# A change to a kernel

A Trainium2 kernel in Tile for eight cores. Each change is traced through the code before it is run; then its result is given, and at the end why.

## The inputs

From the reference program:

~~~python
kernel_name = 'mk_perceiver_d1_seqx_r4_fdb3e6'
~~~

The reference program's inputs, by name, type and shape, before any split over the cores:

~~~text
x: bfloat16 [2, 64, 1024]
ctx_4096: bfloat16 [2, 1024, 1024]
mask_BxSxS2_ff0: bfloat16 [2, 64, 1024]
L0_xattn_wq: bfloat16 [1024, 4096]
L0_xattn_wk: bfloat16 [1024, 1024]
L0_xattn_wv: bfloat16 [1024, 1024]
L0_xattn_wo: bfloat16 [4096, 1024]
L0_ffn_A: bfloat16 [4, 16, 1024]
L0_ffn_B: bfloat16 [4, 1024, 16]
L0_ffn_Wr: bfloat16 [4, 1024]
~~~

## The kernel

This version passes the check below.

~~~python
import contextlib
import ml_dtypes
import numpy as np
import concourse.bass as bass
from concourse import mybir
BF = mybir.dt.bfloat16
F32 = mybir.dt.float32
ACTF = mybir.ActivationFunctionType
ALU = mybir.AluOpType
GROUPS = [list(range(8))]
EPS = 1e-5
BIG = 3.0e38
def input_shard_spec():
    c = ("core_a", "core_b", "hbm")
    return {
        "ctx_4096": (None, c, None),
        "L0_xattn_wq": (None, c),
        "L0_xattn_wo": (c, None),
    }
def _tables():
    bf = ml_dtypes.bfloat16
    inv = 1.0 / 10000.0 ** (np.arange(0, 128, 2, dtype=np.float32) / np.float32(128))
    pos = np.arange(1024, dtype=np.float32)
    ang = (pos[:, None] * inv[None, :].astype(np.float32)).astype(np.float32).astype(np.float64)
    t = {}
    t["ktab"] = np.concatenate([np.cos(ang), np.sin(ang)], 1).astype(np.float32)
    sc = np.float32(1.0 / np.sqrt(128.0))
    t["qtab"] = np.concatenate([t["ktab"][:64], t["ktab"][:64]], 0) * sc
    l = np.arange(512, dtype=np.float64)
    m = np.arange(256, dtype=np.float64)
    ae = 2 * np.pi * np.outer(l, m) / 512.0
    ao = 2 * np.pi * np.outer(l, 2 * m + 1) / 1024.0
    ec, es, oc, os_ = np.cos(ae), np.sin(ae), np.cos(ao), np.sin(ao)
    alt = np.where(np.arange(512) % 2 == 0, 1.0, -1.0)
    ec[:, 0] = alt
    es[:, 0] = 0.0
    fwd = np.concatenate([ec, oc, es, os_], 1)
    t["fwd"] = fwd.reshape(4, 128, 1024).transpose(1, 0, 2).astype(bf)
    iec = np.cos(ae).T * (2.0 / 1024)
    iec[0] = alt / 1024.0
    ies = np.sin(ae).T * (2.0 / 1024)
    ies[0] = 0.0
    inv_m = np.concatenate([iec, oc.T * (2.0 / 1024), ies, os_.T * (2.0 / 1024)], 0)
    t["invm"] = inv_m.reshape(8, 128, 512).transpose(1, 0, 2).astype(bf)
    f = np.concatenate([2 * m, 2 * m + 1])
    f[0] = 512.0
    wgt = np.full(512, 2.0 / 1024)
    wgt[0] = 1.0 / 1024
    j = np.arange(128)
    th = 2 * np.pi * np.outer(f, j) / 1024
    cj = np.stack([np.cos(th) * wgt[:, None], np.sin(th) * wgt[:, None]], 1)
    cj[0, 1] = 0.0
    t["cj"] = cj.reshape(4, 128, 2, 128).transpose(1, 0, 2, 3).astype(bf)
    ph = 2 * np.pi * np.outer(f, 128 * np.arange(8)) / 1024
    cC = np.stack([np.cos(ph), -np.sin(ph)], 0)
    cC = cC.reshape(2, 4, 128, 8).transpose(2, 0, 1, 3)
    t["cC"] = np.repeat(cC[..., None], 16, axis=-1).astype(bf)
    eye16 = np.eye(16)
    s1 = np.tile(eye16, (8, 1))
    dm = np.zeros((8, 16, 2, 4, 16))
    for c in range(8):
        dm[c, :, 0, c % 4, :] = eye16
        dm[c, :, 1, c % 4, :] = eye16 if c < 4 else -eye16
    t["cb"] = np.concatenate(
        [np.eye(128), dm.reshape(128, 128), s1, -s1, 0.5 * s1, -0.5 * s1, wgt.reshape(4, 128).T], 1
    ).astype(bf)
    bm = np.repeat(np.repeat(np.eye(8), 16, 0)[:, :, None], 8, 2).reshape(128, 64)
    tie = np.where(np.arange(128) < 64, 1.0, 1.0 - 2.0 ** -21)[:, None]
    t["cf"] = np.concatenate([bm, s1, tie, np.tile(s1, (1, 8))], 1).astype(np.float32)
    t["selT"] = s1.T.astype(np.float32)
    return {k: np.ascontiguousarray(v) for k, v in t.items()}
def kernel(tc, ins, outs):
    nc = tc.nc
    with tc.manual_schedule(engines={
        mybir.EngineType.PE, mybir.EngineType.DVE, mybir.EngineType.Activation, mybir.EngineType.SP,
        mybir.EngineType.Pool,
    }):
        _body(tc, nc, ins, outs)
def _body(tc, nc, ins, outs):
    tabs = _tables()
    d = {k: nc.inline_tensor(v, name="c_" + k) for k, v in tabs.items()}
    x = ins["x"][:, :, :].flatten_outer_dims()
    ctx = ins["ctx_4096"]
    mask = ins["mask_BxSxS2_ff0"]
    wq, wk, wv, wo = (ins["L0_xattn_" + n] for n in ("wq", "wk", "wv", "wo"))
    fA, fB, fWr = ins["L0_ffn_A"], ins["L0_ffn_B"], ins["L0_ffn_Wr"]
    out = outs[0]
    with (
        tc.sbuf_pool(name="const", bufs=1) as cp,
        tc.sbuf_pool(name="work", bufs=2) as wp,
        tc.psum_pool(name="ptp", bufs=2) as ptp,
        tc.psum_pool(name="pkv", bufs=2) as pkv,
        tc.psum_pool(name="psc", bufs=2) as psc,
        contextlib.ExitStack() as es,
    ):
        V, S, T, G = nc.vector, nc.scalar, nc.tensor, nc.gpsimd
        cb = cp.tile([128, 324], BF, name="cb")
        S.dma_start(cb[:, 0:128], d["cb"][:, 0:128])
        ident = cb[:, 0:128]
        S.preload_act_table_set("natural_log_exp_and_others")
        ctx_s = [cp.tile([128, 1024], BF, name=f"ctx{b}") for b in range(2)]
        for b in range(2):
            nc.sync.dma_start(ctx_s[b][:], ctx[b, :, :])
        wk_s = [cp.tile([128, 8, 256], BF, name=f"wk{p}") for p in range(4)]
        wv_s = [cp.tile([128, 8, 256], BF, name=f"wv{p}") for p in range(4)]
        def load_w(dst, w, p):
            cols = slice(p * 256, (p + 1) * 256)
            nc.sync.dma_start(dst[p][:], w[:, cols].rearrange("(k p) n -> p k n", p=128))
        def load_w2(dst, w, cols):
            for h in range(2):
                nc.sync.dma_start(
                    dst[:, 4 * h:4 * h + 4, :],
                    w[512 * h:512 * h + 512, cols].rearrange("(k p) n -> p k n", p=128),
                )
        load_w2(wk_s[0], wk, slice(0, 256))
        pid = nc.sync.partition_id()
        ktab = cp.tile([128, 128], F32, name="ktab_s")
        nc.sync.dma_start(ktab[:], d["ktab"][bass.ds(pid * 128, 128), :])
        load_w2(wk_s[1], wk, slice(256, 512))
        load_w2(wk_s[2], wk, slice(512, 768))
        x_s = cp.tile([128, 1024], BF, name="x_s")
        nc.sync.dma_start(x_s[:], x)
        load_w(wk_s, wk, 3)
        qtab = cp.tile([128, 128], F32, name="qtab_s")
        nc.sync.dma_start(qtab[:], d["qtab"][:, :])
        wq_s = cp.tile([128, 8, 512], BF, name="wq_s")
        load_w2(wq_s, wq, slice(0, 512))
        mask_s = cp.tile([128, 2, 1024], BF, name="mask_s")
        nc.sync.dma_start(mask_s[0:64, :, :], mask[:, :, :].rearrange("b t s -> t b s"))
        load_w(wv_s, wv, 0)
        load_w(wv_s, wv, 1)
        epsc = cp.tile([128, 1], F32, name="epsc")
        V.memset(epsc[:], EPS)
        ones = cp.tile([128, 128], F32, name="ones")
        G.memset(ones[:], 1.0)
        lg = cp.tile([16, 10], F32, name="lg")
        G.memset(lg[:], BIG)
        zero = cp.tile([128, 512], BF, name="zero")
        V.memset(zero[:], 0.0)
        pz = pkv.tile([128, 512], F32, name="kv")
        for _ in range(5):
            T.matmul(pz[:], zero[:, 0:128], zero[:], start=True, stop=True)
        ctxT = [cp.tile([128, 8, 128], BF, name=f"ctxT{b}") for b in range(2)]
        for b in range(2):
            for h in range(2):
                pt = (ptp, psc)[b].tile([128, 4, 128], BF, name=("pt", "sc")[b])
                for k in range(4):
                    kk = 4 * h + k
                    T.transpose(pt[:, k, :], ctx_s[b][:, kk * 128:(kk + 1) * 128], ident)
                if h == 0:
                    V.tensor_copy(ctxT[b][:, 0:4, :], pt[:])
                else:
                    S.copy(ctxT[b][:, 4:8, :], pt[:])
        def proj(w, p, mid=None):
            pk = pkv.tile([128, 2, 256], F32, name="kv")
            seq = [(b, 4 * kh + k) for kh in range(2) for b in range(2) for k in range(4)]
            for n, (b, k) in enumerate(seq):
                if n == 8 and mid:
                    mid()
                T.matmul(pk[:, b, :], ctxT[b][:, k, :], w[p][:, k, :], start=(n == 0), stop=(n == 15))
            return pk
        def rope(dst, ps, tab, scale=None):
            t1 = wp.tile([128, 4, 2, 64], BF, name="rt1")
            t2 = wp.tile([128, 4, 2, 64], BF, name="rt2")
            def mul(o, a, t):
                if scale is None:
                    V.tensor_tensor(o, a, t, ALU.mult)
                else:
                    V.scalar_tensor_tensor(o, a, scale, t, ALU.mult, ALU.mult)
            mul(
                t1[:].rearrange("p h i f -> p (h i) f"), ps.rearrange("p h i f -> p (h i) f"),
                tab[:, 0:64].unsqueeze(1).broadcast_to([128, 8, 64]),
            )
            s4 = tab[:, 64:128].unsqueeze(1).broadcast_to([128, 4, 64])
            for i in range(2):
                mul(t2[:, :, i, :], ps[:, :, 1 - i, :], s4)
            V.tensor_tensor(dst[:, :, 0, :], t1[:, :, 0, :], t2[:, :, 0, :], ALU.subtract)
            V.tensor_tensor(dst[:, :, 1, :], t1[:, :, 1, :], t2[:, :, 1, :], ALU.add)
        ksend = cp.tile([128, 8, 2, 128], BF, name="ksend")
        vsend = [cp.tile([128, 8, 128], BF, name=f"vsend{b}") for b in range(2)]
        krecv = cp.tile([128, 8, 2, 128], BF, name="krecv")
        vrecv = [cp.tile([128, 8, 128], BF, name=f"vrecv{b}") for b in range(2)]
        recv = [cp.tile([128, 512], BF, name=f"recv{n}") for n in range(2)]
        full = cp.tile([128, 1024], BF, name="full")
        krecv_f = krecv[:].rearrange("p r b f -> p r (b f)")
        cc = es.enter_context(tc.collective(
            replica_groups=GROUPS, sems=6,
            shared_outs=[krecv_f, vrecv[0][:], vrecv[1][:], recv[0][:], recv[1][:], full[:]],
        ))
        def krope(pk):
            kn = wp.tile([128, 4, 2, 64], BF, name="kn")
            rope(kn, pk[:].rearrange("p b (h i f) -> p (b h) i f", h=2, i=2), ktab)
            return kn
        def ktr(p, kn, evac=S.copy):
            pt = ptp.tile([128, 2, 2, 128], BF, name="pt")
            for h in range(2):
                for b in range(2):
                    T.transpose(pt[:, h, b, :], kn[:, b * 2 + h, :, :], ident[:])
            evac(ksend[:, 2 * p:2 * p + 2, :, :], pt[:])
        def vmm(pv, b, piece):
            for k in range(8):
                T.matmul(
                    pv[:, (piece % 2) * 256:(piece % 2 + 1) * 256], ctxT[b][:, k, :], wv_s[piece][:, k, :],
                    start=(k == 0), stop=(k == 7),
                )
        def vevac(pv, b, pair, evac=S.copy):
            evac(vsend[b][:, 4 * pair:4 * pair + 4, :], pv[:].rearrange("p (h d) -> p h d", h=4))
        def vtile():
            return pkv.tile([128, 512], F32, name="kv")
        def gate(ap):
            G.memset(ap, 0.0)
        def exchange(i, dst, src):
            inc = cc.remote_dma_broadcast_einops(
                dst, src, remote_sem=cc.sems[i], rearrange="R p S f -> S p R f",
            )
            cc.wait_inc(cc.sems[i], inc, acquire=[dst])
        pk0 = proj(wk_s, 0)
        kn0 = krope(pk0)
        pk1 = proj(wk_s, 1)
        kn1 = krope(pk1)
        sx = cp.tile([128, 2], F32, name="sx")
        junk = wp.tile([128, 1024], BF, name="junk")
        S.activation(junk[:], x_s[:], ACTF.Copy, accum_out=sx[:, 0:1])
        nmean = cp.tile([128, 1], F32, name="nmean")
        G.tensor_scalar(nmean[:], sx[:, 0:1], -1.0 / 1024, None, ALU.mult)
        pk2 = proj(wk_s, 2, mid=lambda: ktr(0, kn0))
        xm = wp.tile([128, 1024], BF, name="xm")
        S.activation(xm[:], x_s[:], ACTF.Identity, bias=nmean[:], scale=1.0)
        kn2 = krope(pk2)
        xmT = wp.tile([128, 8, 128], BF, name="xmT")
        def mid3():
            ktr(1, kn1, V.tensor_copy)
            for h in range(2):
                pt = psc.tile([128, 4, 128], BF, name="sc")
                for k in range(4):
                    kk = 4 * h + k
                    T.transpose(pt[:, k, :], xm[:, kk * 128:(kk + 1) * 128], ident)
                S.copy(xmT[:, 4 * h:4 * h + 4, :], pt[:])
        pk3 = proj(wk_s, 3, mid=mid3)
        junk = wp.tile([128, 1024], BF, name="junk")
        S.activation(junk[:], x_s[:], ACTF.Square, bias=nmean[:], scale=1.0, accum_out=sx[:, 1:2])
        kn3 = krope(pk3)
        ktr(2, kn2)
        V.tensor_copy(mask_s[64:128, :, :], mask_s[0:64, :, :])
        lnv = cp.tile([128, 1], F32, name="lnv")
        S.activation(lnv[:], sx[:, 1:2], ACTF.Ln, bias=epsc[:], scale=1.0 / 1024)
        rs = cp.tile([128, 1], F32, name="rs")
        S.activation(rs[:], lnv[:], ACTF.Exp, scale=-0.5)
        pq = psc.tile([128, 4, 2, 64], F32, name="sc")
        for k in range(8):
            T.matmul(pq[:], xmT[:, k, :], wq_s[:, k, :], start=(k == 0), stop=(k == 7))
        ktr(3, kn3)
        exchange(0, krecv_f, ksend[:].rearrange("p r b f -> p r (b f)"))
        gate(wv_s[2][0:1, 0, 0:1])
        load_w(wv_s, wv, 2)
        load_w(wv_s, wv, 3)
        wo_s = cp.tile([128, 4, 1024], BF, name="wo_s")
        nc.sync.dma_start(wo_s[:], wo[:, :].rearrange("(h p) n -> p h n", p=128))
        qh = wp.tile([128, 4, 2, 64], BF, name="kn")
        rope(qh, pq[:], qtab, rs[:])
        pv00 = vtile()
        vmm(pv00, 0, 0)
        pv10 = vtile()
        vmm(pv10, 1, 0)
        qT = cp.tile([128, 2, 4, 64], BF, name="qT")
        p2 = ptp.tile([128, 4, 128], BF, name="pt")
        for h in range(4):
            T.transpose(p2[:, h, :], qh[:, h, :, :], ident)
        V.tensor_copy(
            qT[:].rearrange("p b h t -> p h b t"), p2[:].rearrange("p h (b t) -> p h b t", b=2)
        )
        vmm(pv00, 0, 1)
        vevac(pv00, 0, 0)
        PT = [cp.tile([128, 8, 2, 128], BF, name=f"PT{b}") for b in range(2)]
        oT = cp.tile([128, 4, 2, 64], BF, name="oT")
        def scores(b, t):
            ps = psc.tile([128, 1024], F32, name="sc")
            for h in range(2):
                T.matmul(
                    ps[:, h * 512:(h + 1) * 512], qT[:, b, 2 * t:2 * t + 2, :],
                    krecv[:, 4 * h:4 * h + 4, b, :], start=True, stop=True,
                )
            sm = wp.tile([128, 1024], F32, name=f"sm{b}")
            mx = wp.tile([128, 1], F32, name=f"mx{b}")
            V.tensor_tensor_reduce(
                sm[:], ps[:], mask_s[:, b, :], 1.0, -BIG, ALU.add, ALU.max, mx[:]
            )
            nmx = wp.tile([128, 1], F32, name=f"nmx{b}")
            S.mul(nmx[:], mx[:], -1.0)
            return sm, nmx
        def expo(b, sm, nmx):
            pp = wp.tile([128, 1024], BF, name=f"pp{b}")
            ss = wp.tile([128, 1], F32, name=f"ss{b}")
            S.activation(pp[:], sm[:], ACTF.Exp, bias=nmx[:], scale=1.0, accum_out=ss[:])
            return pp, ss
        def diag(b, ss):
            rr = wp.tile([128, 1], F32, name="rr")
            V.reciprocal(rr[:], ss[:])
            dg = wp.tile([128, 128], BF, name=f"dg{b}")
            V.tensor_scalar(dg[:], ident, rr[:], None, ALU.mult)
            return dg
        def ptrans(b, t, pp, dg):
            for h in range(2):
                if h == 0:
                    pt = ptp.tile([128, 4, 128], F32, name="pt")
                else:
                    pt = psc.tile([128, 4, 128], F32, name="sc")
                for k in range(4):
                    kk = h * 4 + k
                    T.matmul(pt[:, k, :], pp[:, kk * 128:(kk + 1) * 128], dg[:], start=True, stop=True)
                if h == 0:
                    V.tensor_copy(PT[b][:, 0:4, t, :], pt[:])
                else:
                    S.copy(PT[b][:, 4:8, t, :], pt[:])
        def av(b):
            po = pkv.tile([128, 4, 64], F32, name="kv")
            for k in range(8):
                T.matmul(po[:], vrecv[b][:, k, :], PT[b][:, k, :, :], start=(k == 0), stop=(k == 7))
            V.tensor_copy(oT[:, :, b, :], po[:])
        pp00, ss00 = expo(0, *scores(0, 0))
        pp01, ss01 = expo(0, *scores(0, 1))
        vmm(pv10, 1, 1)
        pp10, ss10 = expo(1, *scores(1, 0))
        pv01 = vtile()
        vmm(pv01, 0, 2)
        sc11 = scores(1, 1)
        vevac(pv10, 1, 0)
        pv11 = ptp.tile([128, 512], F32, name="pt")
        vmm(pv11, 1, 2)
        vmm(pv01, 0, 3)
        pp11, ss11 = expo(1, *sc11)
        dg00 = diag(0, ss00)
        dg01 = diag(0, ss01)
        dg10 = diag(1, ss10)
        vevac(pv01, 0, 1, V.tensor_copy)
        exchange(1, vrecv[0][:], vsend[0][:])
        gate(cb[0:1, 128:129])
        nc.sync.dma_start(cb[:, 128:324], d["cb"][:, 128:324])
        ptrans(0, 0, pp00, dg00)
        vmm(pv11, 1, 3)
        dg11 = diag(1, ss11)
        vevac(pv11, 1, 1)
        exchange(2, vrecv[1][:], vsend[1][:])
        id8 = cp.tile([128, 128], BF, name="id8")
        G.tensor_scalar(id8[:], ident, 0.125, None, ALU.mult)
        awn = cp.tile([68, 2, 512], BF, name="awn")
        nc.sync.dma_start(awn[0:64, :, :], fA[:, :, :].rearrange("e r (i f) -> (e r) i f", i=2))
        nc.sync.dma_start(awn[64:68, :, :], fWr[:, :].rearrange("e (i f) -> e i f", i=2))
        bn = cp.tile([128, 4, 8, 16], BF, name="bn")
        nc.sync.dma_start(
            bn[:].rearrange("p e k r -> p e (k r)"), fB[:, :, :].rearrange("e (p k) r -> p e (k r)", p=128)
        )
        fwd = cp.tile([128, 4, 1024], BF, name="fwd")
        gate(fwd[0:1, 0, 0:1])
        nc.sync.dma_start(fwd[:], d["fwd"][:, :, :])
        ptrans(0, 1, pp01, dg01)
        ptrans(1, 0, pp10, dg10)
        aw2 = cp.tile([68, 8, 128], BF, name="aw2")
        for i, op in ((0, ALU.add), (1, ALU.subtract)):
            G.tensor_tensor(
                aw2[:, 4 * i:4 * i + 4, :].rearrange("p k f -> p (k f)"), awn[:, 0, :], awn[:, 1, :], op
            )
        bnp = cp.tile([128, 8, 4, 16], BF, name="bnp")
        G.tensor_copy(bnp[:].rearrange("p k e r -> p e k r"), bn[:])
        ptrans(1, 1, pp11, dg11)
        av(0)
        av(1)
        pw = [psc.tile([128, 512], F32, name="sc") for _ in range(2)]
        for n in range(2):
            T.matmul(pw[n][:], id8[:], x_s[:, n * 512:(n + 1) * 512], start=True, stop=False)
        part = [cp.tile([128, 512], BF, name=f"part{n}") for n in range(2)]
        for n in range(2):
            sl = slice(n * 512, (n + 1) * 512)
            for h in range(4):
                T.matmul(pw[n][:], oT[:, h, :, :], wo_s[:, h, sl], start=False, stop=(h == 3))
            (V.tensor_copy, S.copy)[n](part[n][:], pw[n][:])
        for n in range(2):
            inc = cc.remote_dma_broadcast_einops(
                recv[n][:], part[n][:], remote_sem=cc.sems[3 + n], rearrange="R (S p) f -> S (R p) f",
                sizes={"p": 16},
            )
            cc.wait_inc(cc.sems[3 + n], inc, acquire=[recv[n][:]])
        invm = cp.tile([128, 8, 512], BF, name="invm_s")
        cC = cp.tile([128, 2, 4, 8, 16], BF, name="cC")
        gate(cC[0:1, 0, 0, 0, 0:1])
        nc.sync.dma_start(cC[:], d["cC"][:, :, :, :, :])
        cj = cp.tile([128, 4, 2, 128], BF, name="cj")
        nc.sync.dma_start(cj[:], d["cj"][:, :, :, :])
        cf = cp.tile([128, 209], F32, name="cf")
        nc.sync.dma_start(cf[:], d["cf"][:, :])
        selT = cp.tile([16, 128], F32, name="selT")
        nc.sync.dma_start(selT[:], d["selT"][:, :])
        nc.sync.dma_start(invm[:], d["invm"][:, :, :])
        dmat = cb[:, 128:256]
        sel = cb[:, 256:320].rearrange("p (i t) -> p i t", i=4)
        wgt0 = cb[:, 320:321]
        bmask = cf[:, 0:64].rearrange("p (c k) -> p c k", c=8)
        sel32 = cf[:, 64:80]
        tie = cf[:, 80:81]
        same_t = cf[:, 81:209]
        i16 = cb[0:16, 0:16]
        wgt32 = cp.tile([128, 1], F32, name="wgt32")
        V.tensor_copy(wgt32[:], wgt0)
        BT = cp.tile([64, 128, 8], BF, name="BT")
        pb = ptp.tile([64, 8, 128], BF, name="pt")
        for k in range(8):
            T.transpose(pb[:, k, :], bnp[:, k, :, :], ident)
        S.activation(BT[:].rearrange("e p k -> e k p"), pb[:], ACTF.Copy, scale=4.0)
        awT = cp.tile([128, 8, 68], BF, name="awT")
        pa = ptp.tile([128, 8, 68], BF, name="pt")
        for k in range(8):
            T.transpose(pa[:, k, :], aw2[:, k, :], ident[0:68, 0:68])
        V.tensor_copy(awT[:], pa[:])
        def butterfly(dst, s):
            for i in range(2):
                for j in range(4):
                    sl = slice(j * 128, (j + 1) * 128)
                    yield dst(i, j), recv[0][:, sl], sel[:, s, :], True
                    yield dst(i, j), recv[1][:, sl], sel[:, s + i, :], False
        pab = pkv.tile([128, 2, 4, 16], F32, name="kv")
        for o, l, r, first in butterfly(lambda i, j: pab[:, i, j, :], 0):
            T.matmul(o, l, r, start=first, stop=not first)
        ab = cp.tile([128, 2, 4, 16], BF, name="ab")
        V.tensor_copy(ab[:], pab[:])
        def dft(dst, src):
            for c in range(8):
                i = (c // 2) % 2
                for j in range(4):
                    T.matmul(
                        dst[:, c, :], fwd[:, j, c * 128:(c + 1) * 128], src[:, i, j, :],
                        start=(j == 0), stop=(j == 3),
                    )
        def dft_rows(dst, half):
            for c in range(4 * half, 4 * half + 4):
                i = (c // 2) % 2
                for j in range(4):
                    T.matmul(
                        dst[:, c % 4, :], fwd[:, j, c * 128:(c + 1) * 128], awT[:, 4 * i + j, :],
                        start=(j == 0), stop=(j == 3),
                    )
        pX = pkv.tile([128, 8, 16], F32, name="kv")
        dft(pX, ab)
        pEA = [psc.tile([128, 2, 512], F32, name="sc") for _ in range(2)]
        pEO = [t[:, 0, 0:64].rearrange("p (j t) -> p j t", j=4) for t in pEA]
        pAF = [t[:, 1, 0:272].rearrange("p (c r) -> p c r", c=4) for t in pEA]
        for n, (o, l, r, first) in enumerate(butterfly(lambda i, j: pEO[i][:, j, :], 2)):
            T.matmul(o, l, r, start=(n % 8 == 0), stop=False)
        sqx = cp.tile([128, 8, 16], F32, name="sqx")
        S.square(sqx[:], pX[:])
        P = cp.tile([128, 4, 16], BF, name="P")
        V.tensor_tensor(P[:], sqx[:, 0:4, :], sqx[:, 4:8, :], ALU.add)
        XX = cp.tile([128, 4, 4, 16], F32, name="XX")
        S.copy(XX[:, 0:2, :, :].rearrange("p a c t -> p (a c) t"), pX[:])
        S.copy(XX[:, 2, :, :], pX[:, 4:8, :])
        S.activation(XX[:, 3, :, :], pX[:, 0:4, :], ACTF.Copy, scale=-1.0)
        PC = [cp.tile([128, 4, 8, 16], BF, name=f"PC{i}") for i in range(2)]
        for i in range(2):
            V.tensor_tensor(
                PC[i][:], P[:].unsqueeze(2).broadcast_to([128, 4, 8, 16]), cC[:, i, :, :, :], ALU.mult
            )
        pv0 = ptp.tile([16, 1], F32, name="pt")
        for q in range(4):
            T.matmul(pv0[:], P[:, q, :], cj[:, q, 0, 0:1], start=(q == 0), stop=(q == 3))
        pc = pkv.tile([128, 128], F32, name="kv")
        for i in range(2):
            for q in range(4):
                T.matmul(
                    pc[:], PC[i][:, q, :, :].rearrange("p c t -> p (c t)"), cj[:, q, i, :],
                    start=(i == 0 and q == 0), stop=(i == 1 and q == 3),
                )
        ve = cp.tile([16, 1], F32, name="ve")
        V.tensor_scalar(ve[:], pv0[:], 1.0 / 1024, EPS, ALU.mult, ALU.add)
        sc2 = cp.tile([16, 2], F32, name="sc2")
        V.reciprocal(sc2[:, 0:1], ve[:])
        V.scalar_tensor_tensor(sc2[:, 1:2], pv0[:], -1.0, sc2[:, 0:1], ALU.mult, ALU.mult)
        lnv1 = cp.tile([16, 1], F32, name="lnv1")
        S.activation(lnv1[:], ve[:], ACTF.Ln)
        rs1 = cp.tile([16, 1], F32, name="rs1")
        S.activation(rs1[:], lnv1[:], ACTF.Exp, scale=-0.5)
        dr = cp.tile([16, 16], F32, name="dr")
        S.activation(dr[:], i16, ACTF.Copy, scale=rs1[:])
        pbc = ptp.tile([128, 2], F32, name="pt")
        T.matmul(pbc[:], selT[:], sc2[:], start=True, stop=True)
        bc = cp.tile([128, 2], F32, name="bc")
        S.copy(bc[:], pbc[:])
        dft_rows(pAF[0], 0)
        AF = cp.tile([128, 8, 68], BF, name="AF")
        co = cp.tile([128, 128], F32, name="co")
        V.tensor_scalar(co[:], pc[:], tie, None, ALU.mult)
        m8 = cp.tile([128, 8], F32, name="m8")
        V.max(m8[:], co[:])
        e = cp.tile([128, 128], F32, name="e")
        S.activation(e[:], co[:], ACTF.Exp, bias=bc[:, 1:2], scale=bc[:, 0:1])
        m8x = cp.tile([128, 8, 8], F32, name="m8x")
        V.tensor_tensor(m8x[:], bmask, m8[:].unsqueeze(1).broadcast_to([128, 8, 8]), ALU.mult)
        pg = ptp.tile([128, 64], F32, name="pt")
        T.matmul(pg[:], same_t, m8x[:].rearrange("p c k -> p (c k)"), start=True, stop=True)
        prb = pkv.tile([128, 16], F32, name="kv")
        T.matmul(prb[:], ones[0:16, :], dr[:], start=True, stop=True)
        dft_rows(pAF[1], 1)
        g64 = cp.tile([128, 64], F32, name="g64")
        V.tensor_copy(g64[:], pg[:])
        t8 = cp.tile([128, 8], F32, name="t8")
        V.max(t8[:], g64[:])
        S.activation(AF[:, 0, :], pAF[0][:, 0, :], ACTF.Copy, scale=wgt32[:])
        S.mul(AF[:, 1:4, :], pAF[0][:, 1:4, :], 2.0 / 1024)
        w = cp.tile([128, 128], BF, name="w")
        sw = cp.tile([128, 1], F32, name="sw")
        V.scalar_tensor_tensor(w[:], co[:], t8[:, 5:6], e[:], ALU.is_ge, ALU.mult, accum_out=sw[:])
        rB = cp.tile([128, 16], F32, name="rB")
        S.copy(rB[:], prb[:])
        pwt = ptp.tile([128, 2, 4, 16], F32, name="pt")
        T.matmul(pwt[:].rearrange("p i c t -> p (i c t)"), w[:], dmat, start=True, stop=True)
        rS = cp.tile([128, 16], F32, name="rS")
        V.tensor_scalar(rS[:], sel32, sw[:], None, ALU.mult)
        psb = pkv.tile([128, 16], F32, name="kv")
        T.matmul(psb[:], ones[:], rS[:], start=True, stop=True)
        wab = cp.tile([128, 2, 4, 16], BF, name="wab")
        V.tensor_copy(wab[:], pwt[:])
        pW = ptp.tile([128, 8, 16], F32, name="pt")
        dft(pW, wab)
        S.mul(AF[:, 4:8, :], pAF[1][:], 2.0 / 1024)
        sF = cp.tile([128, 16], F32, name="sF")
        V.reciprocal(sF[:], psb[:])
        V.tensor_tensor(sF[:], sF[:], rB[:], ALU.mult)
        XS = cp.tile([128, 4, 64], F32, name="XS")
        for i, eng in ((0, V), (1, G)):
            eng.tensor_tensor(
                XS[:, 2 * i:2 * i + 2, :].rearrange("p a (c t) -> p (a c) t", t=16),
                XX[:, 2 * i:2 * i + 2, :, :].rearrange("p a c t -> p (a c) t"),
                sF[:].unsqueeze(1).broadcast_to([128, 8, 16]), ALU.mult,
            )
        T1 = cp.tile([128, 2, 64], F32, name="T1")
        T2 = cp.tile([128, 2, 64], F32, name="T2")
        pWf = pW[:].rearrange("p (a c) t -> p a (c t)", a=2)
        V.tensor_tensor(T1[:], XS[:, 0:2, :], pWf[:, 0:1, :].broadcast_to([128, 2, 64]), ALU.mult)
        V.tensor_tensor(T2[:], XS[:, 2:4, :], pWf[:, 1:2, :].broadcast_to([128, 2, 64]), ALU.mult)
        Gm = cp.tile([128, 8, 16], BF, name="Gm")
        V.tensor_tensor(Gm[:].rearrange("p (a c) t -> p a (c t)", a=2), T1[:], T2[:], ALU.add)
        X2 = cp.tile([128, 8, 16], BF, name="X2")
        V.tensor_tensor(
            X2[:], Gm[:], XX[:, 0:2, :, :].rearrange("p a c t -> p (a c) t"), ALU.add
        )
        sq2 = cp.tile([128, 8, 16], BF, name="sq2")
        S.square(sq2[:], X2[:])
        def idft(i):
            cs = (2 * i, 2 * i + 1, 4 + 2 * i, 5 + 2 * i)
            for j in range(4):
                for c in cs:
                    T.matmul(
                        pEO[i][:, j, :], invm[:, c, j * 128:(j + 1) * 128], Gm[:, c, :],
                        start=False, stop=(j == 3 and c == cs[-1]),
                    )
        idft(0)
        pl = pkv.tile([16, 4], F32, name="kv")
        for c in range(8):
            T.matmul(pl[:], X2[:, c, :], AF[:, c, 64:68], start=(c == 0), stop=(c == 7))
        pq2 = pkv.tile([16, 1], F32, name="kv")
        for c in range(8):
            T.matmul(pq2[:], sq2[:, c, :], cj[:, c % 4, 0, 0:1], start=(c == 0), stop=(c == 7))
        idft(1)
        pmT = ptp.tile([64, 16], F32, name="pt")
        for c in range(8):
            T.matmul(pmT[:], AF[:, c, 0:64], X2[:, c, :], start=(c == 0), stop=(c == 7))
        V.tensor_copy(lg[:, 0:4], pl[:])
        g8 = cp.tile([16, 8], F32, name="g8")
        V.max(g8[:], lg[:])
        dl = cp.tile([16, 4], F32, name="dl")
        V.tensor_scalar(dl[:], lg[:, 0:4], g8[:, 6:7], None, ALU.subtract)
        rep = cp.tile([16, 10], F32, name="rep")
        V.match_replace(rep[:], g8[:], lg[:], BIG)
        xeo = cp.tile([128, 2, 4, 16], F32, name="xeo")
        for i in range(2):
            V.tensor_copy(xeo[:, i, :, :], pEO[i])
        xlh = cp.tile([128, 2, 4, 16], BF, name="xlh")
        for n, op in ((0, ALU.add), (1, ALU.subtract)):
            G.tensor_tensor(xlh[:, n, :, :], xeo[:, 0, :, :], xeo[:, 1, :, :], op)
        lnv2 = cp.tile([16, 1], F32, name="lnv2")
        S.activation(lnv2[:], pq2[:], ACTF.Ln, bias=epsc[0:16, :], scale=1.0 / 1024)
        rs2 = cp.tile([16, 1], F32, name="rs2")
        S.activation(rs2[:], lnv2[:], ACTF.Exp, scale=-0.5)
        eg = cp.tile([16, 4], F32, name="eg")
        S.activation(eg[:], dl[:], ACTF.Exp, scale=rs2[:])
        mT = cp.tile([64, 16], F32, name="mT")
        S.copy(mT[:], pmT[:])
        gs = cp.tile([16, 1], F32, name="gs")
        gx = cp.tile([16, 4], F32, name="gx")
        V.scalar_tensor_tensor(gx[:], rep[:, 0:4], BIG, eg[:], ALU.is_ge, ALU.mult, accum_out=gs[:])
        po = [(psc if n < 2 else pkv).tile([16, 256], F32, name="sc" if n < 2 else "kv") for n in range(4)]
        for n in range(4):
            for k in range(2):
                T.matmul(
                    po[n][:, k * 128:(k + 1) * 128], xlh[:, n // 2, (n % 2) * 2 + k, :], ident,
                    start=(k == 0), stop=False,
                )
        gr = cp.tile([16, 1], F32, name="gr")
        V.reciprocal(gr[:], gs[:])
        ge = cp.tile([16, 4, 16], BF, name="ge")
        V.scalar_tensor_tensor(
            ge[:], gx[:].unsqueeze(2).broadcast_to([16, 4, 16]), gr[:],
            rs2[:].unsqueeze(2).broadcast_to([16, 4, 16]), ALU.mult, ALU.mult,
        )
        pgt = ptp.tile([64, 16], F32, name="pt")
        T.matmul(pgt[:], ge[:].rearrange("p e r -> p (e r)"), i16, start=True, stop=True)
        gmT = cp.tile([64, 16], BF, name="gmT")
        V.tensor_tensor(gmT[:], mT[:], pgt[:], ALU.mult)
        ob = cp.tile([16, 1024], BF, name="ob")
        for n in range(4):
            T.matmul(po[n][:], gmT[:], BT[:, n * 32:(n + 1) * 32, :], start=False, stop=True)
            (V.tensor_copy if n % 2 == 0 else S.copy)(ob[:, n * 256:(n + 1) * 256], po[n][:])
        inc = cc.remote_dma_broadcast_einops(
            full[:], ob[:], remote_sem=cc.sems[5], repeat="R p f -> S (R p) f",
        )
        cc.wait_inc(cc.sems[5], inc, acquire=[full[:]])
        nc.sync.dma_start(out[:, :, :].flatten_outer_dims(), full[:])
~~~

## The check

Each version is built for the chip and then run in the instruction-level simulator with its race detector on. The run must end, and the outputs must be finite and agree with the reference within bounds. A version can fail by a data race, a semaphore race, a deadlock, NaN or inf, wrong values, a read of memory that it has not written, or a refusal by the build. The simulator fills memory that was never written with NaN and refuses most reads of bytes that still belong to an earlier tile. Tile gives a tile its slot at its first write; tiles of one tag take their slots in the order in which the code first writes them, while other ready work may be reordered; a deadlock over slots is found when the kernel is built.

## Change 1, to the kernel above

~~~diff
--- before.py
+++ after.py
@@ -133,8 +133,11 @@
         V.memset(epsc[:], EPS)
         ones = cp.tile([128, 128], F32, name="ones")
         G.memset(ones[:], 1.0)
-        lg = cp.tile([16, 10], F32, name="lg")
-        G.memset(lg[:], BIG)
+        onesb = cp.tile([1, 16], BF, name="onesb")
+        G.memset(onesb[:], 1.0)
+        pad = cp.tile([1, 10], BF, name="pad")
+        G.memset(pad[:], BIG)
+        G.memset(pad[:, 0:4], 0.0)
         zero = cp.tile([128, 512], BF, name="zero")
         V.memset(zero[:], 0.0)
         pz = pkv.tile([128, 512], F32, name="kv")
@@ -417,13 +420,19 @@
                     sl = slice(j * 128, (j + 1) * 128)
                     yield dst(i, j), recv[0][:, sl], sel[:, s, :], True
                     yield dst(i, j), recv[1][:, sl], sel[:, s + i, :], False
-        pab = pkv.tile([128, 2, 4, 16], F32, name="kv")
-        for o, l, r, first in butterfly(lambda i, j: pab[:, i, j, :], 0):
-            T.matmul(o, l, r, start=first, stop=not first)
+        pab = [pkv.tile([128, 4, 16], F32, name="kv") for _ in range(2)]
+        for i in range(2):
+            for j in range(4):
+                T.matmul(
+                    pab[i][:, j, :], recv[i][:, j * 128:(j + 1) * 128], sel[:, 0, :], start=True, stop=True
+                )
+        lo = cp.tile([128, 4, 16], F32, name="lo")
+        V.tensor_copy(lo[:], pab[0][:])
         ab = cp.tile([128, 2, 4, 16], BF, name="ab")
-        V.tensor_copy(ab[:], pab[:])
+        V.tensor_tensor(ab[:, 0, :, :], lo[:], pab[1][:], ALU.add)
+        V.tensor_tensor(ab[:, 1, :, :], lo[:], pab[1][:], ALU.subtract)
         def dft(dst, src):
-            for c in range(8):
+            for c in (0, 1, 4, 5, 2, 3, 6, 7):
                 i = (c // 2) % 2
                 for j in range(4):
                     T.matmul(
@@ -470,59 +479,54 @@
                 )
         ve = cp.tile([16, 1], F32, name="ve")
         V.tensor_scalar(ve[:], pv0[:], 1.0 / 1024, EPS, ALU.mult, ALU.add)
-        sc2 = cp.tile([16, 2], F32, name="sc2")
+        sc2 = cp.tile([16, 3], F32, name="sc2")
         V.reciprocal(sc2[:, 0:1], ve[:])
         V.scalar_tensor_tensor(sc2[:, 1:2], pv0[:], -1.0, sc2[:, 0:1], ALU.mult, ALU.mult)
         lnv1 = cp.tile([16, 1], F32, name="lnv1")
         S.activation(lnv1[:], ve[:], ACTF.Ln)
-        rs1 = cp.tile([16, 1], F32, name="rs1")
-        S.activation(rs1[:], lnv1[:], ACTF.Exp, scale=-0.5)
-        dr = cp.tile([16, 16], F32, name="dr")
-        S.activation(dr[:], i16, ACTF.Copy, scale=rs1[:])
-        pbc = ptp.tile([128, 2], F32, name="pt")
+        S.activation(sc2[:, 2:3], lnv1[:], ACTF.Exp, scale=0.5)
+        pbc = ptp.tile([128, 3], F32, name="pt")
         T.matmul(pbc[:], selT[:], sc2[:], start=True, stop=True)
-        bc = cp.tile([128, 2], F32, name="bc")
+        bc = cp.tile([128, 3], F32, name="bc")
         S.copy(bc[:], pbc[:])
         dft_rows(pAF[0], 0)
         AF = cp.tile([128, 8, 68], BF, name="AF")
+        m8 = cp.tile([128, 8], F32, name="m8")
+        V.max(m8[:], pc[:])
+        m8x = cp.tile([128, 8, 8], F32, name="m8x")
+        V.scalar_tensor_tensor(
+            m8x[:], m8[:].unsqueeze(1).broadcast_to([128, 8, 8]), tie, bmask, ALU.mult, ALU.mult
+        )
         co = cp.tile([128, 128], F32, name="co")
         V.tensor_scalar(co[:], pc[:], tie, None, ALU.mult)
-        m8 = cp.tile([128, 8], F32, name="m8")
-        V.max(m8[:], co[:])
         e = cp.tile([128, 128], F32, name="e")
         S.activation(e[:], co[:], ACTF.Exp, bias=bc[:, 1:2], scale=bc[:, 0:1])
-        m8x = cp.tile([128, 8, 8], F32, name="m8x")
-        V.tensor_tensor(m8x[:], bmask, m8[:].unsqueeze(1).broadcast_to([128, 8, 8]), ALU.mult)
         pg = ptp.tile([128, 64], F32, name="pt")
         T.matmul(pg[:], same_t, m8x[:].rearrange("p c k -> p (c k)"), start=True, stop=True)
-        prb = pkv.tile([128, 16], F32, name="kv")
-        T.matmul(prb[:], ones[0:16, :], dr[:], start=True, stop=True)
+        selS = cp.tile([128, 16], F32, name="selS")
+        G.tensor_scalar(selS[:], sel32, bc[:, 2:3], None, ALU.mult)
         dft_rows(pAF[1], 1)
-        g64 = cp.tile([128, 64], F32, name="g64")
-        V.tensor_copy(g64[:], pg[:])
         t8 = cp.tile([128, 8], F32, name="t8")
-        V.max(t8[:], g64[:])
+        V.max(t8[:], pg[:])
         S.activation(AF[:, 0, :], pAF[0][:, 0, :], ACTF.Copy, scale=wgt32[:])
         S.mul(AF[:, 1:4, :], pAF[0][:, 1:4, :], 2.0 / 1024)
         w = cp.tile([128, 128], BF, name="w")
         sw = cp.tile([128, 1], F32, name="sw")
         V.scalar_tensor_tensor(w[:], co[:], t8[:, 5:6], e[:], ALU.is_ge, ALU.mult, accum_out=sw[:])
-        rB = cp.tile([128, 16], F32, name="rB")
-        S.copy(rB[:], prb[:])
         pwt = ptp.tile([128, 2, 4, 16], F32, name="pt")
         T.matmul(pwt[:].rearrange("p i c t -> p (i c t)"), w[:], dmat, start=True, stop=True)
         rS = cp.tile([128, 16], F32, name="rS")
-        V.tensor_scalar(rS[:], sel32, sw[:], None, ALU.mult)
+        V.tensor_scalar(rS[:], selS[:], sw[:], None, ALU.mult)
         psb = pkv.tile([128, 16], F32, name="kv")
         T.matmul(psb[:], ones[:], rS[:], start=True, stop=True)
         wab = cp.tile([128, 2, 4, 16], BF, name="wab")
-        V.tensor_copy(wab[:], pwt[:])
+        for i in range(2):
+            V.tensor_copy(wab[:, i, :, :], pwt[:, i, :, :])
         pW = ptp.tile([128, 8, 16], F32, name="pt")
         dft(pW, wab)
         S.mul(AF[:, 4:8, :], pAF[1][:], 2.0 / 1024)
         sF = cp.tile([128, 16], F32, name="sF")
         V.reciprocal(sF[:], psb[:])
-        V.tensor_tensor(sF[:], sF[:], rB[:], ALU.mult)
         XS = cp.tile([128, 4, 64], F32, name="XS")
         for i, eng in ((0, V), (1, G)):
             eng.tensor_tensor(
@@ -551,10 +555,11 @@
                         pEO[i][:, j, :], invm[:, c, j * 128:(j + 1) * 128], Gm[:, c, :],
                         start=False, stop=(j == 3 and c == cs[-1]),
                     )
+        pl = pkv.tile([16, 10], F32, name="kv")
+        T.matmul(pl[:], onesb[:], pad[:], start=True, stop=False)
         idft(0)
-        pl = pkv.tile([16, 4], F32, name="kv")
         for c in range(8):
-            T.matmul(pl[:], X2[:, c, :], AF[:, c, 64:68], start=(c == 0), stop=(c == 7))
+            T.matmul(pl[:, 0:4], X2[:, c, :], AF[:, c, 64:68], start=False, stop=(c == 7))
         pq2 = pkv.tile([16, 1], F32, name="kv")
         for c in range(8):
             T.matmul(pq2[:], sq2[:, c, :], cj[:, c % 4, 0, 0:1], start=(c == 0), stop=(c == 7))
@@ -562,13 +567,12 @@
         pmT = ptp.tile([64, 16], F32, name="pt")
         for c in range(8):
             T.matmul(pmT[:], AF[:, c, 0:64], X2[:, c, :], start=(c == 0), stop=(c == 7))
-        V.tensor_copy(lg[:, 0:4], pl[:])
         g8 = cp.tile([16, 8], F32, name="g8")
-        V.max(g8[:], lg[:])
+        V.max(g8[:], pl[:])
         dl = cp.tile([16, 4], F32, name="dl")
-        V.tensor_scalar(dl[:], lg[:, 0:4], g8[:, 6:7], None, ALU.subtract)
+        V.tensor_scalar(dl[:], pl[:, 0:4], g8[:, 6:7], None, ALU.subtract)
         rep = cp.tile([16, 10], F32, name="rep")
-        V.match_replace(rep[:], g8[:], lg[:], BIG)
+        V.match_replace(rep[:], g8[:], pl[:], BIG)
         xeo = cp.tile([128, 2, 4, 16], F32, name="xeo")
         for i in range(2):
             V.tensor_copy(xeo[:, i, :, :], pEO[i])
@@ -586,6 +590,12 @@
         gs = cp.tile([16, 1], F32, name="gs")
         gx = cp.tile([16, 4], F32, name="gx")
         V.scalar_tensor_tensor(gx[:], rep[:, 0:4], BIG, eg[:], ALU.is_ge, ALU.mult, accum_out=gs[:])
+        ge = cp.tile([16, 4, 16], BF, name="ge")
+        V.tensor_copy(ge[:], gx[:].unsqueeze(2).broadcast_to([16, 4, 16]))
+        dr2 = cp.tile([16, 16], BF, name="dr2")
+        G.tensor_scalar(dr2[:], i16, rs2[:], gs[:], ALU.mult, ALU.divide)
+        pgt = ptp.tile([64, 16], F32, name="pt")
+        T.matmul(pgt[:], ge[:].rearrange("p e r -> p (e r)"), dr2[:], start=True, stop=True)
         po = [(psc if n < 2 else pkv).tile([16, 256], F32, name="sc" if n < 2 else "kv") for n in range(4)]
         for n in range(4):
             for k in range(2):
@@ -593,15 +603,6 @@
                     po[n][:, k * 128:(k + 1) * 128], xlh[:, n // 2, (n % 2) * 2 + k, :], ident,
                     start=(k == 0), stop=False,
                 )
-        gr = cp.tile([16, 1], F32, name="gr")
-        V.reciprocal(gr[:], gs[:])
-        ge = cp.tile([16, 4, 16], BF, name="ge")
-        V.scalar_tensor_tensor(
-            ge[:], gx[:].unsqueeze(2).broadcast_to([16, 4, 16]), gr[:],
-            rs2[:].unsqueeze(2).broadcast_to([16, 4, 16]), ALU.mult, ALU.mult,
-        )
-        pgt = ptp.tile([64, 16], F32, name="pt")
-        T.matmul(pgt[:], ge[:].rearrange("p e r -> p (e r)"), i16, start=True, stop=True)
         gmT = cp.tile([64, 16], BF, name="gmT")
         V.tensor_tensor(gmT[:], mT[:], pgt[:], ALU.mult)
         ob = cp.tile([16, 1024], BF, name="ob")
~~~

### Trace

1. The hunks, in order.
 - Setup: `lg` [16,10] goes; `onesb` [1,16] bf16 and `pad` [1,10] bf16 come, filled by three Pool memsets.
 - `pab` splits into two `kv` tiles [128,4,16]; `lo` fp32 is added; `ab` is built by an add and a subtract; `dft` visits c in a new order.
 - `sc2`, `pbc`, `bc` grow to 3 columns; `rs1`, `dr`, `prb`, `rB`, `g64` go. `m8` reads `pc`, `m8x` applies `tie`, `selS` is new on Pool, `t8` reads `pg`, and `wab` is copied in halves.
 - `pl` becomes [16,10], seeded by a K=1 matmul before `idft(0)`.
 - `max`, `dl` and `match_replace` read `pl` in PSUM.
 - `ge`, new `dr2` and `pgt` move ahead of `po`; `gr` goes.

2. Does `pad` hold finite values, and in the right columns? `G.memset(pad[:], BIG)` writes 3.0e38 as bf16, below the bf16 maximum of about 3.39e38, so some finite v near 3.0e38. `G.memset(pad[:, 0:4], 0.0)` overwrites columns 0 to 3 of the same tile; this write-after-write is tracked by Tile, so the order holds. Result: four zeros, six v.

3. Does the butterfly still give the same `ab`? Formerly for s=0 the i=0 half was recv0·s1 + recv1·s1, and i=1 used `sel[:, 1, :]`, which is -s1. Now `pab[0]` is recv0·s1 and `pab[1]` is recv1·s1; `ab` halves are lo+pab1 and lo-pab1, the same values. Each add takes one SBUF and one PSUM tensor; the Trainium skill (PSUM) allows at most one PSUM tensor input on VectorE. Each of the eight matmuls is a whole group on its own columns; a start clears bits, not data, so earlier columns survive.

4. Can the extra `kv` tile jam its tag? With two slots the order is pab0 s0, pab1 s1, pX s0, pc s1, psb s0, pl s1, pq2 s0, po2 s1, po3 s0. pX waits for the `lo` copy; pc waits for both `ab` ops; psb waits for the readers of pX (`sqx`, the `XX` copies); pl waits for `V.max(m8[:], pc[:])` and `co`; pq2 waits for `V.reciprocal(sF[:], psb[:])`; po2 waits for `match_replace`; po3 waits for the `Ln` on pq2. None of these readers depends on a later PE instruction in a cycle.

5. New `dft` order (0,1,4,5,2,3,6,7): i=(c//2)%2 is 0 for the first four and 1 for the rest. Each c is finished before the next start, writing `dst[:, c, :]`, so all eight are written once. PE may begin on half 0 while VectorE makes half 1: for `ab` that reads pab1 in s1 while PE writes pX in s0. For `wab`, VectorE reads pwt while PE writes pW; ptp order pb s0, pa s1, pv0 s0, pbc s1, pg s0, pwt s1, pW s0 puts them in different banks. No collision.

6. Does the normalisation survive? Column 2 of `sc2` is exp(0.5·ln ve) = sqrt(ve). `selT` broadcasts it so `bc[p,2]` belongs to token p%16. `selS` is sel32 times that, then `rS` times `sw`; the ones matmul gives sqrt(ve_t)·sum, whose reciprocal equals rs1/sum. Formerly sF was multiplied by rB = rs1. Equal. Pool reads `cf` and `bc`, both SBUF. `bc` is written by `S.copy` before; `rS` on VectorE waits for Pool, which waits only for ScalarE.

7. Could the threshold miss by rounding? Before, m8 was the top 8 of co = fl(pc·tie). Now m8 is the top 8 of pc and `m8x` computes (m8·tie)·bmask. tie is positive per partition, so rounding is monotone and fl(m8·tie) gives the same fp32 numbers; bmask is 0 or 1. Values reaching `pg` are those of before, and `co >= t8[:,5:6]` selects alike. `V.max` over `pg` in PSUM replaces a copy; VectorE may read PSUM. pW takes pg's slot only after that read.

8. Is `pl` written and accumulated properly? The seed `T.matmul(pl[:], onesb[:], pad[:], start=True, stop=False)` writes 16×10: columns 0–3 zero, 4–9 v, setting bits. `idft(0)` runs between, on pEA's banks and with start False, so it does not clear pl's bank. The eight matmuls with start=False add into 0:4 from c=0 to c=7. `stop` has no hardware effect by the Trainium skill (PSUM), so on a chip columns 4–9 are readable. All 40+ bytes per row are written before `V.max`.

9. Routing: the top 8 of ten are six v, then the two best logits, so `g8[:,6:7]` is the largest. `match_replace` puts fp32 BIG on six pads and two logits. Whether v is above or below BIG does not matter, since `gx` tests only `rep[:, 0:4]`. g8 is SBUF, pl the one PSUM tensor, and the skill's PSUM input limit also exempts that match pair.

10. Tail: `ge` copies gx over 16 r; `dr2` = i16·rs2/gs on Pool, operands all SBUF. gs holds at least exp(0)=1, so off-diagonals are 0/gs = 0, not NaN. pgt[(e r), t] = gx·rs2/gs of token t, as before but with two bf16 roundings, about 0.4% each at worst, on the ffn term only. Is `divide` legal on Pool? The Trainium skill does not say; nothing printed rejects it.

11. pgt now precedes `po` on PE. It needs ge, dr2, rs2, gs, which rest on pl, pq2 and eg, none on po. pgt is in ptp s0, freed by T1/T2's reads of pW; pmT is s1. No cycle. Names removed (`lg`, `rs1`, `dr`, `rB`, `prb`, `g64`, `gr`) have no remaining reader; `ones` is still read by psb.

12. No fault followed. The riskiest new access is the full read of `pl` after a partial accumulation, closed by the start=True seed covering all ten columns. Pool's divide and extra rounding leave a small doubt. The forecast is a pass.

Verdict before the run: it passes the check (chance of passing: 85 in 100).

### Result

The version was refused by the build.

~~~text
AssertionError: tensor_scalar on nc.gpsimd: op0=mult and op1=divide must each be one of bypass, add, subtract, mult, max, min, is_equal, is_gt, is_ge, is_le, is_lt, the Pool engine's TENSOR_SCALAR op set (neuron-cc: NCC_IXCG966 "Instruction engine check failed (Pool)"; a bit-vector op pair is a Vector-engine-only form there, NCC_IBIR766). not_equal and the bit-vector ops run on nc.vector.tensor_scalar; divide, pow, mod and abs_max on neither engine's tensor_scalar
~~~

## Trying a fix

The message refuses a Pool `tensor_scalar` with op0=mult and op1=divide. Only `G.tensor_scalar(dr2[:], i16, rs2[:], gs[:], ALU.mult, ALU.divide)`, which the change added, has that pair. Step 10 of the trace asked whether `divide` is legal on Pool and let it stand. The message also says that `divide` is on neither engine's `tensor_scalar`, so moving the line to VectorE would not help. The change's other Pool `tensor_scalar`, for `selS`, uses only mult, which is in the listed set; no other `divide` is printed. The repair has to supply 1/gs as a [16,1] fp32 scalar and multiply by it. `V.reciprocal` into `gr`, as in the passing kernel, does so, while the diagonal stays on Pool and `pgt` stays ahead of `po`.

~~~diff
--- before.py
+++ after.py
@@ -594,5 +594,7 @@
         V.tensor_copy(ge[:], gx[:].unsqueeze(2).broadcast_to([16, 4, 16]))
         dr2 = cp.tile([16, 16], BF, name="dr2")
-        G.tensor_scalar(dr2[:], i16, rs2[:], gs[:], ALU.mult, ALU.divide)
+        gr = cp.tile([16, 1], F32, name="gr")
+        V.reciprocal(gr[:], gs[:])
+        G.tensor_scalar(dr2[:], i16, rs2[:], gr[:], ALU.mult, ALU.mult)
         pgt = ptp.tile([64, 16], F32, name="pt")
         T.matmul(pgt[:], ge[:].rearrange("p e r -> p (e r)"), dr2[:], start=True, stop=True)
~~~

Both Pool ops are now mult, and both pointer scalars are fp32. `gs` is at least 1, so `gr` is finite and off-diagonal entries stay zero. The new tile takes 4 bytes per partition, and the reciprocal waits only for `gx`, so no cycle arises. The build stopped before any run, so the PSUM reads of `pl`, its seeding matmul and the bf16 roundings remain untested; they carry the remaining doubt. A pass is expected. Chance of passing: 86 in 100.

The patched version passed the check.

The pass confirms that removing `divide` clears the refusal and that nothing behind it fails the check, in the simulator and not on a chip. For the check the patch cures the fault. It gives up the one-op quotient on Pool. The reciprocal stands after the `ge` copy in VectorE's stream; before that copy would also do. "4 bytes per partition" is the data alone; SBUF tiles are padded to 32 bytes.

## Why change 1 failed

The rule is that every op of a Pool `tensor_scalar`, op1 included, must be in the set that the builder accepts for that engine. It comes from the build's message. Before the change these lines were protected because VectorE formed the quotient with `V.reciprocal(gr[:], gs[:])` and a multiplying `scalar_tensor_tensor`, so no Pool instruction had to divide. Operand memory, shapes and ordering play no part.

On a chip. The build refuses this version, so no program exists and nothing reaches a chip.

The trace in hindsight. Step 10 met the fatal line and passed it: it asked whether `divide` is legal on Pool and closed on "nothing printed rejects it". Step 12 then reduced this to "a small doubt". The printed code held a warning. No other call uses `ALU.divide`, and the Pool `tensor_scalar` calls of the passing kernel, `nmean` and `id8`, use `ALU.mult`. That shows an untried operation, though not the op list itself.

The slot accounting holds: step 11 puts `pgt` in the ptp slot freed by pW, which agrees with the order pW s0, pmT s1, pgt s0. Step 4 rightly says that pc waits for both `ab` ops, because `pab[1]` is in s1. Step 6's claim that Pool "waits only for ScalarE" is slightly too strong: `selS` also reads `sel32`, which the DMA into `cf` fills, though this adds no cycle. The patched version left all these lines alone and passed.

To carry over. When a change puts a new ALU operation into a Pool `tensor_scalar`, check each op, op1 included, against the set the builder accepts for that engine; `divide` is in neither the Pool nor the Vector form, whereas reciprocal on VectorE followed by `mult` was accepted here.
